# A change to a kernel

A Trainium2 kernel in raw Bass. Each change is traced through the code before it is run; then its result is given, and at the end why.

## The inputs

From the reference program:

~~~python
kernel_name = 'mk_conv_preact_d4_conv_nhwc32_db3b4f'
~~~

The reference program's inputs, by name, type and shape:

~~~text
x: float32 [16, 224, 224, 32]
L0_conv_W: float32 [32, 2]
L0_conv_b: float32 [2]
L1_conv_W: float32 [4, 3, 3, 32, 32]
L1_conv_b: float32 [4, 32]
L2_conv_R_real: float32 [32, 32, 32, 32]
L2_conv_R_imag: float32 [32, 32, 32, 32]
L2_conv_W: float32 [32, 32]
L2_conv_b: float32 [32]
L3_conv_R_real: float32 [32, 32, 32, 32]
L3_conv_R_imag: float32 [32, 32, 32, 32]
L3_conv_W: float32 [32, 32]
L3_conv_b: float32 [32]
~~~

## The kernel

This version passes the check below. Parts that the changes do not touch are left out, as marked.

~~~python
import concourse.bass as bass
from concourse import mybir
from contextlib import ExitStack
import numpy as np
f32 = mybir.dt.float32
bf16 = mybir.dt.bfloat16
i32 = mybir.dt.int32
ALU = mybir.AluOpType
ACT = mybir.ActivationFunctionType
AX = mybir.AxisListType
SIZE = 224
C = 32
P = 128
HR = SIZE // 2
QG = P // C
NBLK = SIZE // QG
BANK = 512
MODES = 32
KP = 2 * MODES
MAXOFF = 28
EPS = 1e-5
NPIX = SIZE * SIZE // QG
RP = SIZE + 4
# ... lines 24 to 26 left out
def constants():
    r = np.arange(SIZE, dtype=np.float64)
    n = np.arange(MODES, dtype=np.float64)
    root = np.sqrt(1.0 / SIZE)
    ang = 2 * np.pi * np.outer(n, r) / SIZE
    wave = np.stack([np.cos(ang), -np.sin(ang)]) * root
    dct = np.cos(np.pi * (r[None, :] + 0.5) * n[:, None] / SIZE)
    dct *= np.where(n == 0, root, np.sqrt(2.0 / SIZE))[:, None]
    dctj = dct.reshape(MODES, 2, HR).transpose(2, 1, 0)
    fwd = wave.reshape(2, 2, 16, SIZE).transpose(1, 0, 2, 3).reshape(KP, SIZE)
    fwdr = np.zeros((4, 4, QG, 4, KP))
    for blk in range(4):
        for l4 in range(4):
            for i in range(QG):
                for g in range(4):
                    l = 16 * blk + 4 * g + l4
                    if l < NBLK:
                        fwdr[blk, l4, i, g] = fwd[:, QG * l + i]
    inv = (wave * np.where(n == 0, 1.0, 2.0)[:, None]).reshape(KP, SIZE)
    invs = np.zeros((KP, 2, QG, 32))
    for t in range(2):
        for lane in range(QG):
            for j in range(28):
                invs[:, t, lane, j] = inv[:, QG * jb_of(7 * t + j // QG, lane) + j % QG]
    rows = np.zeros((QG, 32, 2, KP))
    for i in range(QG):
        for l in range(32):
            rows[i, l, 0] = wave.reshape(KP, SIZE)[:, QG * l + i]
            if l >= SKIP:
                rows[i, l, 1] = wave.reshape(KP, SIZE)[:, QG * (SECOND + l) + i]
# ... lines 57 to 64 left out
    pair = (ch[:, None] // 2 == ch[None, :] // 2) / (2.0 * QG)
    same = (ch[:, None] == ch[None, :]) / float(QG)
    out = {
        "k_fwdr": fwdr.reshape(64, 4, KP), "k_dctj": dctj, "k_dcti": np.tile(dct, (4, 1)),
        "k_invs": np.tile(invs.reshape(KP, 2, P), (2, 1, 1)), "k_rowf": rows.reshape(P, 2, KP),
        "k_colf": cols.reshape(P, 4, KP),
        "k_ident": np.eye(P), "k_pair": pair, "k_same": same,
        "k_rows": np.tile(np.arange(MAXOFF), (P, 1)), "k_cols": QG * np.arange(CMB)[None, :] + (p // C)[:, None],
# ... lines 73 to 100 left out
def shift_conv_forward(nc, NB, x, w1, b1, w0, b0, con, statm, xpad, x2s, spec):
    ctx = ExitStack()
    with Semaphores(nc) as sems, ctx:
# ... lines 104 to 107 left out
        CHQ = 28
        TILES = 16
        UNITS = 14
        SLOTS = UNITS + 2
        LPN = 2 * SIZE
        LW = SIZE + 4
        RING = 4
        OUTS = 2
        PIECES = (0, 4, 7, 11, 14)
        GROUPS = UNITS // 2
        PAIRS = UNITS // 2
        NSPEC = 4
        TN = 16 * 2 * CHQ
        image = [sb(f"image{i}", [P, NPIX]) for i in range(3)]
        sign = [sb(f"sign{i}", [P, (rows + 2) * LW], bf16) for i, rows in enumerate((16, 12))]
        rin = [sb(f"rin{i}", [P, CHQ * C]) for i in range(RING)]
# ... lines 124 to 129 left out
        xsum = sb("xsum", [P, TILES])
        xsq = sb("xsq", [P, TILES])
        nx = sb("nx", [P, 1])
        addsum = sb("addsum", [P, TILES])
# ... lines 134 to 140 left out
        rmask = sb("rmask", [P, 8 * CHQ], bf16)
        cmask = sb("cmask", [P, 2 * CHQ], bf16)
# ... lines 143 to 166 left out
        wps = ctx.enter_context(nc.psum_tensor("A_wps", [P, BANK], f32))
        mps = wps[:, 0:16]
        in_full = [sem(f"in_full{i}") for i in range(RING)]
        tile_turned = sem("tile_turned")
        pad_done = sem("pad_done")
        off_ready = sem("off_ready")
        off_seen = sem("off_seen")
        off_taken = sem("off_taken")
        pe_seen = sem("pe_seen")
        shift_added = sem("shift_added")
        a_full = sem("a_full")
        a_copied = sem("a_copied")
        fix_ready = sem("fix_ready")
        fixed = sem("fixed")
        sign_full = sem("sign_full")
        sign_rest = sem("sign_rest")
        conv_full = sem("conv_full")
        conv_added = sem("conv_added")
        tout_read = sem("tout_read")
        rowspec_full = sem("rowspec_full")
        col_read = sem("col_read")
        spec_full = sem("spec_full")
        spec_sb = sem("spec_sb")
        spec_stored = sem("spec_stored")
        stored = [sem(f"stored{i}") for i in range(3)]
        mean_in = sem("mean_in")
        mean_out = sem("mean_out")
        var_in = sem("var_in")
        var_out = sem("var_out")
        nk_ready = sem("nk_ready")
        junk_done = sem("junk_done")
        nx_ready = sem("nx_ready")
        step = sem("step")
        wload = sem("wload")
        setup = sem("setup")
        block = ctx.enter_context(nc.Block())
        x_pix = x.rearrange("b r q c -> (b r q) c")
        pad_pix = xpad.rearrange("r q c -> (r q) c")
        X_BY = [2, 4, 6, 7, 8, 10, 11, 12, 14, 16, 16, 16, 16, 16, 16, 16]
        S_BY = [1, 2, 3, 4, 5, 6, 7, 8, 9, 10, 12, 14, 16, 16, 16, 16]
        def x_tiles(s):
            return range(X_BY[s - 1] if s else 0, X_BY[s])
        def s_tiles(s):
            return range(S_BY[s - 1] if s else 0, S_BY[s])
        def x_at(k):
            s = [k < by for by in X_BY].index(True)
            return k + (S_BY[s - 1] if s else 0)
        def s_at(k, has_x):
            return k + (X_BY[[k < by for by in S_BY].index(True)] if has_x else 0)
# ... lines 216 to 222 stand in the diff
            place = {}
            for s in range(SLOTS):
                if has_v and 1 <= s <= UNITS:
                    place["y", s - 1] = len(place)
                for k in stat_tiles(s) if has_x else ():
                    for op in ("sum", "square"):
                        place[op, k] = len(place)
            return place
        PLACE = {(v, h): junk_place(v, h) for v in (True, False) for h in (True, False)}
        STEADY = 2 * TILES + UNITS
        def junk_x(b, op):
            if isinstance(b, int) and b <= 1:
                return 2 * TILES * b + PLACE[False, True][op]
            return 4 * TILES + STEADY * (b - 2) + PLACE[True, True][op]
        def junk_y(b, n):
            if isinstance(b, int) and b >= NB - 2:
                return 4 * TILES + STEADY * (NB - 2) + UNITS * (b - NB + 2) + n
            return 4 * TILES + STEADY * b + PLACE[True, True]["y", n]
        def ring_base(b):
            if isinstance(b, int) and b == 0:
                return 0
            return 36 * b - 8
        def ring_o(b, n, half):
            if isinstance(b, int) and b == 0:
                return 2 * n + half
            return (3 + 4 * n if n < 3 else 8 + 2 * n) + half
        def ring_t(k):
            return (0, 1, 2, 5, 6, 9, 10, 13)[k]
        def average_no(b, i):
            if i == 4:
                return 4 * b + (8 if isinstance(b, int) and b == NB - 2 else 10)
            return i if isinstance(b, int) and b == -1 else 4 * b + (4, 5, 7)[i - 1]
        def lps(q):
            return image[q].rearrange("p (l f) -> p l f", f=LPN)
        sg = [piece[:].rearrange("p (l f) -> p l f", f=LW) for piece in sign]
        def piece_of(n):
            return [n < last for last in PIECES[1:]].index(True)
        def tile_view(q, k):
            t, ch = divmod(k, 8)
            lo, hi = (0, 16) if t == 0 else (16, 28)
            return lps(q)[:, lo:hi, 2 * CHQ * ch:2 * CHQ * (ch + 1)]
        @block.sync
        def _(sp):
            sp.wait_ge(setup, 1)
            for g in range(SIZE * C // BANK):
                sp.dma_start(xpad[0:29].rearrange("r q c -> r (q c)")[:, g * BANK:(g + 1) * BANK],
                             zrow).then_inc(pad_done, 16)
# ... lines 270 to 280 stand in the diff
                if isinstance(b, int) and b == 0 and k < 8:
                    load(pad_pix[bass.ds(29 * SIZE - back, P * SIZE), :], k, slot)
                else:
                    load(x_pix[bass.ds(b * (SIZE * SIZE) + (k // 8) * (QG * SECOND * SIZE) - back, P * SIZE), :], k, slot)
            def store_spec(b):
                sp.wait_ge(spec_sb, b + 1)
                sp.sem_inc(off_seen, 1)
                plane = spec[bass.ds(b, 1)].rearrange("o p f -> (o p) f")
                planes = plane.rearrange("(g e c) (m y) -> g e m c y", g=4, e=2, m=16)
                for e in range(2):
                    for g in range(4):
                        sp.dma_start(planes[g, e],
                                     specout[64 * e + 16 * g:64 * e + 16 * g + 16, :].rearrange("m (c y) -> m c y", y=MODES)
                                     ).then_inc(spec_stored, 16)
            for k in range(TILES):
                if k >= RING:
                    sp.wait_ge(tile_turned, k - RING + 1)
                load_x(0, k, k % RING)
            sp.wait_ge(pad_done, 16 * (SIZE * C // BANK + 1))
            def body(b, has_x, has_tail):
                back = None
                for s in range(SLOTS):
                    for k in x_tiles(s) if has_x else ():
                        sp.wait_ge(tile_turned, tile_no(b, x_at(k)) - RING + 1)
                        sp.sem_inc(off_seen, 1)
                        load_x(b + 2, k, x_at(k) % RING)
                    for k in s_tiles(s):
                        if k == 0:
                            sp.wait_ge(off_ready, b + 2)
                            sp.sem_inc(off_seen, 1)
                            dy = sp.value_load(offi[0:1, 0:1], min_val=0, max_val=MAXOFF)
                            dx = sp.value_load(offi[0:1, 1:2], min_val=0, max_val=MAXOFF)
                            back = dy * SIZE + dx
                            sp.sem_inc(off_taken, 1)
                        sp.wait_ge(tile_turned, tile_no(b, s_at(k, has_x)) - RING + 1)
                        sp.sem_inc(off_seen, 1)
                        load_shifted(b + 1, k, s_at(k, has_x) % RING, back)
                    if has_tail and s == 6:
                        store_spec(b - 1)
            body(-1, True, False)
            body(0, True, False)
            with sp.Fori(0, (NB - 4) // 3) as i:
                for k in range(3):
                    body(3 * i + 1 + k, True, True)
            body(NB - 3, True, True)
            body(NB - 2, False, True)
            store_spec(NB - 2)
            store_spec(NB - 1)
            sp.wait_ge(spec_stored, 8 * 16 * NB)
        @block.tensor
        def _(pe):
# ... lines 332 to 342 left out
            def statistics(b, i):
                k = average_no(b, i)
                done = b if i == 4 else b - 1
                if not isinstance(done, int) or done > 0:
                    pe.wait_ge(spec_sb, done)
                if i == 1:
                    average(k, [(mps[:, 2:3], con["k_pair"][:], mv[:, 0:1]), (mps[:, 3:4], con["k_same"][:], mv[:, 0:1])])
                elif i == 2:
                    average(k, [(mps[:, 4:5], con["k_pair"][:], sm[:, 2:3])])
                elif i == 3:
                    average(k, [(mps[:, 6:8], ones[0:C, :], wsc[:])])
                else:
                    average(k, [(mps[:, 8:9], con["k_pair"][:], sm[:, 8:9])])
            def lines(n, s, part, step, tap):
                c = piece_of(n)
                first = 4 * (n - PIECES[c]) + s + 1 + step
                return sg[c % 2][part, first:first + 3:2, 1 + tap:1 + tap + SIZE]
# ... lines 360 to 386 left out
            def turn_back(b, q, n):
                pe.wait_ge(conv_added, UNITS * b + n + 1)
                for half in range(2):
                    seq = ring_base(b) + ring_o(b, n, half)
                    side = ring_o(b, n, half) % 2
                    ring_item(seq)
                    for l in range(4):
                        first = (2 * n + l // 2) * LPN + 2 * HR * half
                        last = nc.tensor.transpose(aps[side][0:HR, l * P:(l + 1) * P],
                                                   image[q][:, first:first + 2 * HR].rearrange("p (j s) -> p s j", s=2)[:, l % 2, :], con["k_ident"][:])
                    last.then_inc(a_full, 1)
            def forward_cols(b, q, p):
                if p % 2 == 0:
                    pe.wait_ge(rowspec_full, b * NSPEC + p // 2)
                pe.wait_ge(a_copied, ring_base(b) + ring_o(b, 2 * p + 1, 1) + 1)
                for half in range(2):
                    for G in (2 * p, 2 * p + 1):
                        g = G % 4
                        last = nc.tensor.matmul(vps[32 * g:32 * g + 32, :], con["k_dctj"][:, half, :],
                                                tout[G % OUTS][:, half, :], start=(half == 0), stop=(half == 1),
                                                skip_group_check=True)
                last.then_inc(tout_read, 1)
            rs = rowspec[:, :, :].rearrange("p n (r c) -> p (n r) c", c=C)
            def turn_spec(b, k, seq):
                if k == 0:
                    pe.wait_ge(rowspec_full, (b + 1) * NSPEC)
                ring_item(seq)
                pe.sem_inc(pe_seen, 1)
                for j in range(4):
                    last = nc.tensor.transpose(aps[k % 2][0:64, j * P:(j + 1) * P], rs[:, :, 16 * (k % 2) + 4 * (k // 2) + j], con["k_ident"][:])
                last.then_inc(a_full, 1)
            def forward_rows(b, k, seq):
                pe.wait_ge(a_copied, seq + 1)
                if k == 0:
                    pe.wait_ge(off_ready, min(b + 3, NB) if isinstance(b, int) else b + 3)
                pe.sem_inc(pe_seen, 1)
                cols = colpart[:].rearrange("p (c g y) -> p g c y", c=4, g=4)
                side = slice(64 * (k % 2), 64 * (k % 2) + 64)
                for g in range(4):
                    last = nc.tensor.matmul(wps[side, P * (k // 2):P * (k // 2 + 1)], con["k_fwdr"][:, g, :], cols[:, g],
                                            start=(g == 0), stop=(g == 3), skip_group_check=True)
                last.then_inc(spec_full if k == 7 else col_read, 1)
            def spectrum(b, k, base):
                if k > 0:
                    forward_rows(b, k - 1, base + ring_t(k - 1))
                if k < 8:
                    turn_spec(b, k, base + ring_t(k))
            for i in (1, 2, 3):
                statistics(-1, i)
            def body(b, q, has_v, has_s, has_x, has_tail):
# ... lines 437 to 447 stand in the diff
                    if has_tail and s < 4:
# ... lines 449 to 456 stand in the diff
                for k in range(3):
                    body(3 * i + 1 + k, (1 + k) % 3, True, True, True, True)
            body(NB - 3, (NB - 3) % 3, True, True, True, True)
            body(NB - 2, (NB - 2) % 3, True, True, False, True)
            body(NB - 1, (NB - 1) % 3, True, False, False, True)
            for k in range(8):
                turn_spec(NB - 1, k, ring_base(NB - 1) + 36 + k)
                if k > 0:
                    forward_rows(NB - 1, k - 1, ring_base(NB - 1) + 36 + k - 1)
            forward_rows(NB - 1, 7, ring_base(NB - 1) + 36 + 7)
        @block.scalar
        def _(act):
            def junk_view(k):
                n = 16 if k < 8 else 12
                return junk[:, 0:n * 2 * CHQ].rearrange("p (l f) -> p l f", l=n)
            def junk_free(number):
                if not isinstance(number, int) or number > 0:
                    act.wait_ge(junk_done, number)
            def sum_x(b, q, k, tile):
                act.wait_ge(tile_turned, tile + 1)
                junk_free(junk_x(b, ("sum", k)))
                nc.scalar.activation(junk_view(k), tile_view(q, k), ACT.Copy, accum_out=xsum[:, k:k + 1]).then_inc(junk_done, 1)
            def square_x(b, q, k):
                if k == 0:
                    act.wait_ge(nx_ready, b + 1)
                junk_free(junk_x(b, ("square", k)))
                nc.scalar.activation(junk_view(k), tile_view(q, k), ACT.Square, bias=nx[:],
                                     accum_out=xsq[:, k:k + 1]).then_inc(junk_done, 1)
            def x_tile(b, q, k, tile):
                sum_x(b, q, k, tile)
                square_x(b, q, k)
            def copy_back(b, q, n):
                for half in range(2):
                    act.wait_ge(a_full, ring_base(b) + ring_o(b, n, half) + 1)
                    if half == 0 and (not isinstance(b, int) or b > 0 or n >= OUTS):
                        act.wait_ge(tout_read, PAIRS * b + n // 2)
                    nc.scalar.activation(tout[n % OUTS][:, half, :], aps[ring_o(b, n, half) % 2][0:HR, :], ACT.Copy).then_inc(a_copied, 1)
            def store(b, q, g):
                act.wait_ge(conv_added, UNITS * b + 2 * g + 2)
                cols = slice(4 * LPN * g, 4 * LPN * (g + 1))
                act.dma_start(x2s[bass.ds(b, 1)].rearrange("o p m -> (o p) m")[:, cols], image[q][:, cols]).then_inc(stored[q], 16)
            def copy_rows(b, n):
                act.wait_ge(tout_read, PAIRS * b + min(2 * n + 2, PAIRS))
                rows = P if n < NSPEC - 1 else 64
                nc.scalar.activation(rowspec[0:rows, n, :], vps[0:rows, :], ACT.Copy).then_inc(rowspec_full, 1)
            def copy_cols(b, k, seq):
                act.wait_ge(a_full, seq + 1)
                if k >= 1:
                    act.wait_ge(col_read, b * 7 + k)
# ... lines 506 to 523 left out
            def lower(b, q):
                act.wait_ge(fix_ready, b + 2)
                for strip in (image[q][:, 0:4 * LPN], lps(q)[:, 4:28, 0:2 * CHQ]):
                    last = nc.scalar.activation(strip, strip, ACT.Identity, bias=nbias[:])
                last.then_inc(fixed, 1)
            for k in range(TILES):
# ... lines 530 to 532 left out
            def body(b, q, has_v, has_s, has_x, has_tail):
                for s in range(SLOTS):
# ... lines 535 to 538 left out
                    if has_v and 1 <= s <= UNITS:
# ... lines 540 to 544 left out
                    if has_x and s == 14:
                        root(b + 1)
                    if has_v and s >= 2 and s % 2 == 0:
                        store(b, q, (s - 2) // 2)
                    if has_v and 1 <= s <= UNITS:
                        square(b, q, s - 1)
                    if has_x and s == 14:
                        lower(b + 1, (q + 2) % 3)
                    if has_v and s in (5, 9, 13):
                        copy_rows(b, (s - 5) // 4)
                    for k in stat_tiles(s) if has_x else ():
# ... lines 556 to 571 left out
        def _(dve):
            at = {"base": 0, "n": 0}
            def link(ins):
                at["n"] += 1
                ins.then_inc(step, 1)
                dve.wait_ge(step, at["base"] + at["n"])
# ... lines 578 to 584 left out
            for g in range(1, QG):
# ... lines 586 to 595 left out
            for i in range(QG):
                rows = slice(32 * i, 32 * i + 32)
                for o in range(max(0, i - 1), min(QG, i + 2)):
                    nc.vector.tensor_copy(cfull[rows, :, 32 * o:32 * o + 32], w4[rows, i - o + 1, :, :])
# ... lines 600 to 603 left out
            def guess(b, q):
                dve.wait_ge(tile_turned, 1 if isinstance(b, int) and b == 0 else tile_no(b - 2, x_at(0)) + 1)
                link(nc.vector.tensor_reduce(sm[:, 30:31], image[q][:, 0:2 * CHQ], AX.X, ALU.add))
                nc.vector.tensor_scalar(nx[:], sm[:, 30:31], -0.5 / CHQ, None, ALU.mult).then_inc(nx_ready, 1)
            def statistics(b, i, q):
                if i == 0:
                    dve.wait_ge(junk_done, junk_x(b + 1, ("square", TILES - 1)) + 1)
# ... lines 611 to 641 left out
                if i == 3:
# ... lines 643 to 655 left out
                    nc.vector.tensor_copy(rmask[:].rearrange("p (l j s) -> p l j s", j=CHQ, s=2),
                                          rm[:].rearrange("p (l s) -> p l s", s=2).unsqueeze(2).to_broadcast([P, 4, CHQ, 2]))
                    link(nc.vector.tensor_copy(cmask[:].rearrange("p (j s) -> p j s", s=2),
                                               cm[:].unsqueeze(2).to_broadcast([P, CHQ, 2])))
            def turn_x(q, k, slot, loaded):
                t, ch = divmod(k, 8)
                dve.wait_ge(in_full[slot], loaded)
                nc.vector.transpose(turned_view(image[q], SECOND * t, ch * CHQ, CHQ),
                                    flat_view(rin[slot][:, :])).then_inc(tile_turned, 1)
            def add_shifted(b, q, k, at_tile):
# ... lines 666 to 668 left out
                if k > 0 or not isinstance(b, int) or b >= 0:
                    dve.wait_ge(shift_added, TILES * (b + 1) + k)
                dve.wait_ge(in_full[at_tile % RING], tile_loaded(b, at_tile))
                nc.vector.transpose(moved[:, :].rearrange("p (l q s) -> p q l s", q=CHQ, s=2),
                                    flat_view(rin[at_tile % RING][:, :])).then_inc(tile_turned, 1)
                dve.wait_ge(tile_turned, tile_no(b, at_tile) + 1)
                m = moved[:, :].rearrange("p (l f) -> p l f", f=2 * CHQ)
                lo = 0 if t == 0 else 4
                if ch == 0:
                    link(nc.vector.scalar_tensor_tensor(out=m[:, lo:16, :], in0=m[:, lo:16, :], scalar=nmean[:],
                                                        in1=cmask[:].unsqueeze(1).to_broadcast([P, 16 - lo, 2 * CHQ]),
                                                        op0=ALU.add, op1=ALU.mult))
                    if t == 0:
                        link(nc.vector.tensor_tensor(moved[:, 0:8 * CHQ], moved[:, 0:8 * CHQ], rmask[:], ALU.mult))
                elif t == 0:
                    link(nc.vector.scalar_tensor_tensor(out=moved[:, 0:8 * CHQ], in0=moved[:, 0:8 * CHQ], scalar=nmean[:],
                                                        in1=rmask[:], op0=ALU.add, op1=ALU.mult))
                dst = tile_view(q, k)
                nc.vector.scalar_tensor_tensor(out=dst, in0=m[:, lo:16, :], scalar=lin[:, 0:1], in1=dst, op0=ALU.mult,
                                               op1=ALU.add, accum_out=addsum[:, k:k + 1]).then_inc(shift_added, 1)
            def add_conv(b, q, n):
                if n + 1 in PIECES[1:4]:
                    dve.wait_ge(sign_rest, 3 * b + piece_of(n + 1))
                dve.wait_ge(conv_full, UNITS * b + n + 1)
                dst = image[q][:, 2 * LPN * n:2 * LPN * (n + 1)].rearrange("p (f s) -> p s f", s=2)
                nc.vector.scalar_tensor_tensor(out=dst, in0=cps[n % 2][:, :, 0:LPN], scalar=cbias[q][:], in1=dst,
                                               op0=ALU.add, op1=ALU.add,
                                               accum_out=convsum[q][:, n:n + 1]).then_inc(conv_added, 1)
            def center(b):
                dve.wait_ge(shift_added, TILES * (b + 2))
                link(nc.vector.tensor_reduce(sm[:, 8:9], addsum[:], AX.X, ALU.add))
                dve.sem_inc(mean_in, 1)
            def centered(b, q):
                dve.wait_ge(mean_out, average_no(b, 4) + 1)
                link(nc.vector.tensor_scalar(m1[:], mps[:, 8:9], 1.0 / NPIX, None, ALU.mult))
                nc.vector.scalar_tensor_tensor(out=nk[q][:], in0=m1[:], scalar=-1.0, in1=cbias[q][:],
                                               op0=ALU.mult, op1=ALU.subtract).then_inc(nk_ready, 1)
            def signs(q, c, parts=(0, 1)):
                rows, lines = sg[c % 2], lps(q).rearrange("p l (j s) -> p l s j", s=2)
                lo, hi = 2 * PIECES[c], 2 * PIECES[c + 1]
                for edge, lp, s in ((0, lo - 1, 1), (2 * (hi - lo) + 1, hi, 0)) if 0 in parts else ():
                    if 0 <= lp < 2 * UNITS:
                        nc.vector.tensor_scalar(rows[:, edge, 2:2 + SIZE], lines[:, lp, s, :], m1[:], 2.0, ALU.is_ge, ALU.mult)
                    else:
                        nc.vector.memset(rows[:, edge, 2:2 + SIZE], 1.0)
                for s in parts:
                    last = nc.vector.tensor_scalar(rows[:, 1 + s:1 + s + 2 * (hi - lo):2, 2:2 + SIZE], lines[:, lo:hi, s, :],
                                                   m1[:], 2.0, ALU.is_ge, ALU.mult)
                if 1 in parts:
                    last.then_inc(sign_full if c == 0 else sign_rest, 1)
            def image_statistics(b, q):
                dve.wait_ge(conv_added, (b + 1) * UNITS)
                dve.wait_ge(junk_done, junk_y(b, UNITS - 1) + 1)
                link(nc.vector.tensor_reduce(sm[:, 20:21], convsum[q][:], AX.X, ALU.add))
                link(nc.vector.tensor_reduce(sm[:, 21:22], convsq[q][:], AX.X, ALU.add))
                mean = statm[:, bass.ds(b, 1), 0:1].rearrange("p o s -> p (o s)")
                var = statm[:, bass.ds(b, 1), 1:2].rearrange("p o s -> p (o s)")
                link(nc.vector.tensor_scalar(sm[:, 22:23], sm[:, 20:21], 1.0 / NPIX, None, ALU.mult))
                nc.vector.tensor_copy(mean, sm[:, 22:23])
                link(nc.vector.tensor_scalar(sm[:, 23:24], sm[:, 22:23], nk[q][:], None, ALU.add))
                link(nc.vector.tensor_scalar(sm[:, 24:25], sm[:, 23:24], sm[:, 23:24], None, ALU.mult))
                link(nc.vector.scalar_tensor_tensor(out=sm[:, 25:26], in0=sm[:, 21:22], scalar=1.0 / NPIX, in1=sm[:, 24:25],
                                                    op0=ALU.mult, op1=ALU.subtract))
                nc.vector.tensor_copy(var, sm[:, 25:26])
# ... lines 733 to 739 stand in the diff
                statistics(-1, i, 0)
            def body(b, q, third, has_v, has_s, has_x, has_tail):
                nxt, far = (q + 1) % 3, (q + 2) % 3
                for s in range(SLOTS):
                    if has_v and 0 < s < UNITS:
                        add_conv(b, q, s)
                    if has_tail and s == 3:
                        image_statistics(b - 1, far)
                    if has_x and s in (11, 12):
                        statistics(b + 1, s - 11, far)
                    for k in x_tiles(s) if has_x else ():
                        if k == 0 and has_tail:
                            dve.wait_ge(stored[far], 16 * GROUPS * (third + 1))
                            dve.wait_ge(junk_done, junk_y(b - 1, UNITS - 1) + 1)
                            dve.wait_ge(a_copied, ring_base(b))
                        if k >= 8:
                            dve.wait_ge(junk_done, junk_x(b + 2, ("square", k - 8)) + 1)
                        turn_x(far, k, x_at(k) % RING, tile_loaded(b, x_at(k)))
                        if k == 0:
                            guess(b + 2, far)
                    if has_v and s == 0:
                        add_conv(b, q, s)
                    if has_v and s in (3, 4, 6, 7):
                        signs(q, 2 if s < 5 else 3, (s % 3,) if s < 5 else (s - 6,))
                    for k in s_tiles(s) if has_s else ():
# ... lines 765 to 776 stand in the diff
                        statistics(b + 1, 4, far)
                    if has_s and s == 14:
                        signs(nxt, 1)
                    if has_x and s == 15:
                        statistics(b + 1, 3, far)
            body(-1, 2, None, False, True, True, False)
            body(0, 0, None, True, True, True, False)
            PER = 42
            start = at["n"]
            with dve.Fori(0, (NB - 4) // 3) as i:
                for k in range(3):
                    at["base"], at["n"] = start + (3 * i + k) * PER, 0
                    body(3 * i + 1 + k, (1 + k) % 3, i, True, True, True, True)
                    assert at["n"] == PER, at["n"]
            at["base"], at["n"] = start + (NB - 4) * PER, 0
            body(NB - 3, (NB - 3) % 3, (NB - 4) // 3, True, True, True, True)
            body(NB - 2, (NB - 2) % 3, (NB - 3) // 3, True, True, False, True)
            body(NB - 1, (NB - 1) % 3, (NB - 2) // 3, True, False, False, True)
            image_statistics(NB - 1, (NB - 1) % 3)
        @block.gpsimd
        def _(pool):
            for g in range(QG):
                pool.dma_start(wraw[32 * g:32 * g + 32, :, :, :],
                               w1.rearrange("m h w i o -> i m (h w) o")).then_inc(wload, 16)
            pool.dma_start(braw[:, :, :], b1[:, None, :].to_broadcast([4, QG, C])).then_inc(wload, 16)
            pool.dma_start(w0s[:], w0).then_inc(wload, 16)
            pool.dma_start(b0s[:], b0[None, :].to_broadcast([P, 2])).then_inc(wload, 16)
def mix_modes(nc, NB, rre, rim, wt, bb, con, statm, gscale, spec, mixed, tag):
    ctx = ExitStack()
    with Semaphores(nc) as sems, ctx:
        def sb(name, shape, dt=f32):
            return ctx.enter_context(nc.sbuf_tensor("M" + tag + name, shape, dt))
        def sem(name):
            return sems.new("M" + tag + name)
        CH = 4
        CHUNKS = 16 // CH
        CM = CH * MODES
        WB = 3
        raw = sb("raw", [P, NB, BANK])
        moving = sb("moving", [P, BANK, 2 * NB])
        wmode = [sb(f"wmode{i}", [P, 2 * C, CM]) for i in range(WB)]
        final = wmode[0][:, :, :].rearrange("p i m -> p (i m)").rearrange("p (b m) -> p b m", m=BANK)
        work = sb("work", [P, 6, NB])
        wts = sb("wts", [C, C])
        bcol = sb("bcol", [C, 1])
        wb = sb("wb", [C, NB])
        epst = sb("epst", [P, 1])
        ps = [ctx.enter_context(nc.psum_tensor(f"M{tag}ps{i}", [P, BANK], f32)) for i in range(4)]
        sps = ctx.enter_context(nc.psum_tensor(f"M{tag}sps", [P, BANK], f32))
# ... lines 826 to 842 left out
        def scale(engine, b):
            for high in range(2):
                rows = slice(64 * high, 64 * high + 64)
                last = engine(moving[rows, :, high * NB + b], raw[rows, b, :], gscale[rows, b:b + 1])
# ... lines 847 to 850 left out
        def _(sp):
            def load_weights(k):
                for high in range(2):
                    for po, src in enumerate((rre, rim)):
                        rows = src[:, :, 16 * high + CH * k:16 * high + CH * (k + 1), :]
                        sp.dma_start(wmode[k % WB][64 * high:64 * high + 32, 32 * po:32 * po + 32, :],
                                     rows.rearrange("i j a b -> j i (a b)")).then_inc(w_full[k % WB], 16)
# ... lines 858 to 944 left out
        def _(dve):
            at = [0]
            def link(ins):
                at[0] += 1
                ins.then_inc(step, 1)
                dve.wait_ge(step, at[0])
# ... lines 951 to 983 left out
            link(nc.vector.scalar_tensor_tensor(out=moving[0:32, 0, 0:NB], in0=work[0:32, 1, :], scalar=float(SIZE),
# ... lines 985 to 989 left out
            link(nc.vector.tensor_scalar(wb[:], sps[0:C, 2 * NB:3 * NB], bcol[:], float(SIZE), ALU.add, ALU.mult))
# ... lines 991 to 995 left out
def turned_view(t, j0, q0, wide):
    return t[:, j0 * SIZE:(j0 + 32) * SIZE].rearrange("p (l q s) -> p q l s", q=SIZE, s=2)[:, q0:q0 + wide, :, :]
def flat_view(t):
    return t.rearrange("p (q l s) -> p q l s", l=C // 2, s=2)
def block_columns(t, lane, s):
    return t[:, lane, s * SIZE:(s + 1) * SIZE]
def third_layer(nc, NB, tag, wt, con, gscale, mixed, src, dst, statm, spec):
    ctx = ExitStack()
    with Semaphores(nc) as sems, ctx:
# ... lines 1005 to 1008 left out
        GROUPS = NBLK // 8
# ... lines 1010 to 1012 left out
        EVN = 4 * SIZE
# ... lines 1014 to 1027 left out
        in_full = [[sem(f"in_full{i}_{k}") for k in range(GROUPS)] for i in range(2)]
# ... lines 1029 to 1042 left out
        for k in range(GROUPS):
            PLACES += [("add", 2 * k), ("add", 2 * k + 1),
                       ("rows", k) if k < 4 else (("cols", 0), ("inv", 0), ("inv", 1))[k - 4]]
        PLACE = {what: at for at, what in enumerate(PLACES)}
# ... lines 1047 to 1067 left out
        def slot(par, what):
            return ring[(2 * par + PLACE[what]) % 4]
        @block.sync
        def _(sp):
            def load_mixed(b, par):
                sp.dma_start(vbuf[par][:], mixed[bass.ds(b, 1)].rearrange("o p m -> (o p) m")).then_inc(v_full[par], 16)
            def load(b, par, k):
                cols = slice(2 * EVN * k, 2 * EVN * (k + 1))
                sp.dma_start(im[par][:, cols], src[bass.ds(b, 1)].rearrange("o p m -> (o p) m")[:, cols]).then_inc(in_full[par][k], 16)
# ... lines 1077 to 1080 left out
            def body(b, par, first, last_image):
                if not first and not last_image:
# ... lines 1083 to 1092 left out
                if not first:
# ... lines 1094 to 1107 left out
        def _(pe):
            def slot_free(b, par, what):
# ... lines 1110 to 1112 left out
                return slot(par, what)
# ... lines 1114 to 1129 left out
            def forward_cols(bank, turned):
                pe.wait_ge(slot_taken, turned + 1)
                for p in range(POUT):
                    k = P if p < 3 else 64
                    for h in range(2):
                        last = nc.tensor.matmul(bank[64 * h:64 * h + 64, 0, :], con["k_colf"][0:k, p, :],
                                                gbuf[p][0:k, BANK * h:BANK * h + BANK], start=(p == 0), stop=(p == POUT - 1),
                                                skip_group_check=True)
                last.then_inc(slot_full, 1)
# ... lines 1139 to 1141 left out
            def body(b, par, first, last_image):
                for k in range(GROUPS):
                    if k == 0:
                        pe.wait_ge(w_ready, b + 1)
                    pe.wait_ge(in_full[par][k], (b - par) * 8 + 16)
                    for lane in range(4):
# ... lines 1148 to 1150 left out
                        nc.tensor.matmul(slot(par, ("add", e))[:, lane % 2, 0:2 * SIZE], wnorm[par][:],
                                         im[par][:, EVN * e:EVN * (e + 1)].rearrange("p (m s) -> p s m", s=2)[:, lane % 2, :],
                                         start=True, stop=False, skip_group_check=True)
                    for s in range(2):
# ... lines 1155 to 1157 left out
                        for lane in range(4):
                            rows = slice(32 * lane, 32 * lane + 32)
                            bank = slot(par, ("add", 2 * k + lane // 2))
                            last = nc.tensor.matmul(block_columns(bank, lane % 2, s),
                                                    ubuf[par][rows, t, QG * m:QG * m + QG, :],
                                                    con["k_dcti"][rows, :], start=False, stop=(s == 1), skip_group_check=True)
                            if s == 1 and lane % 2 == 1:
                                last.then_inc(slot_full, 1)
                    if not first and k < 4:
                        forward_rows(b - 1, k, slot_free(b, par, ("rows", k)))
                    if not first and k == 4:
                        forward_cols(slot_free(b, par, ("cols", 0)), number(b, ("rows", 3)))
# ... lines 1170 to 1185 left out
            forward_cols(ring[2], TAIL + 3)
        @block.scalar
        def _(act):
# ... lines 1189 to 1192 left out
            def body(b, par, first):
                for e in range(EV):
# ... lines 1195 to 1197 left out
                    if not first or e >= 2:
# ... lines 1199 to 1211 left out
        def _(dve):
            at = {"base": 0, "n": 0}
            def link(ins):
                at["n"] += 1
                ins.then_inc(step, 1)
                dve.wait_ge(step, at["base"] + at["n"])
            nc.vector.memset(wblk[:], 0.0).then_inc(setup, 1)
            dve.wait_ge(setup, 1)
            dve.wait_ge(wload, 16 * QG)
# ... lines 1221 to 1242 left out
            def add(b, par, e):
# ... lines 1244 to 1246 left out
                nc.vector.scalar_tensor_tensor(out=here, in0=slot(par, ("add", e))[:, :, 0:2 * SIZE], scalar=0.0, in1=here,
# ... lines 1248 to 1252 left out
            def statistics(b, par):
                at["base"], at["n"] = 4 * b, 0
                dve.wait_ge(sq_done, (b + 1) * EV)
                nc.vector.tensor_reduce(sm[:, 0:1], sums[par][:], AX.X, ALU.add)
                link(nc.vector.tensor_reduce(sm[:, 1:2], sqs[par][:], AX.X, ALU.add))
                mean = statm[:, bass.ds(b, 1), 0:1].rearrange("p o s -> p (o s)")
                var = statm[:, bass.ds(b, 1), 1:2].rearrange("p o s -> p (o s)")
                nc.vector.tensor_scalar(mean, sm[:, 0:1], 1.0 / NPIX, None, ALU.mult)
                link(nc.vector.tensor_scalar(sm[:, 2:3], sm[:, 0:1], 1.0 / NPIX, nk[par][:], ALU.mult, ALU.add))
                link(nc.vector.tensor_tensor(sm[:, 3:4], sm[:, 2:3], sm[:, 2:3], ALU.mult))
                link(nc.vector.scalar_tensor_tensor(out=var, in0=sm[:, 1:2], scalar=1.0 / NPIX, in1=sm[:, 3:4],
                                                    op0=ALU.mult, op1=ALU.subtract))
# ... lines 1265 to 1267 left out
            def body(b, par, first, last_image):
                def numbered(what):
                    return number(b, what), slot(par, what)
                if not first:
                    turn_out(b - 1, 1 - par, 0, 0)
                    turn_out(b - 1, 1 - par, 0, 1)
                for e in range(EV):
                    add(b, par, e)
                    if not first:
                        if e in (0, 1):
                            turn_out(b - 1, 1 - par, 1, e)
                        if e == 2:
                            statistics(b - 1, 1 - par)
# ... lines 1281 to 1291 left out
                    if not first:
                        if e in (1, 3, 5, 7):
                            turn_rows(e // 2, *numbered(("rows", e // 2)))
# ... lines 1295 to 1307 left out
            statistics(NB - 1, 1)
            turn_spec(NB - 1, TAIL + POUT, ring[2])
        @block.gpsimd
        def _(pool):
            pool.wait_ge(setup, 1)
            for g in range(QG):
                pool.dma_start(wblk[32 * g:32 * g + 32, 32 * g:32 * g + 32], wt).then_inc(wload, 16)
def last_layer(nc, NB, tag, wt, con, gscale, mixed, src, dst):
    ctx = ExitStack()
    with Semaphores(nc) as sems, ctx:
# ... lines 1318 to 1321 left out
        GROUPS = NBLK // 8
        EV = 2 * GROUPS
        EVN = 4 * SIZE
        GRP = 8 * SIZE
        PIECEQ = 64
        PIECES = 4
# ... lines 1328 to 1336 left out
        in_full = [[sem(f"in_full{i}_{k}") for k in range(GROUPS)] for i in range(2)]
# ... lines 1338 to 1352 left out
        def slot(place):
            return ring[(2 + place) % 4]
        @block.sync
        def _(sp):
            def load_mixed(b, par):
                sp.dma_start(vbuf[par][:], mixed[bass.ds(b, 1)].rearrange("o p m -> (o p) m")).then_inc(v_full[par], 16)
            def load(b, par, k):
                sp.dma_start(im[par][:, GRP * k:GRP * (k + 1)],
                             src[bass.ds(b, 1)].rearrange("o p m -> (o p) m")[:, GRP * k:GRP * (k + 1)]).then_inc(in_full[par][k], 16)
# ... lines 1362 to 1383 left out
        def _(pe):
            def slot_free(b, place):
# ... lines 1386 to 1390 left out
                return slot(place)
# ... lines 1392 to 1399 left out
            def body(b, par, last_image):
                pe.wait_ge(w_ready, b + 1)
                for k in range(GROUPS):
                    pe.wait_ge(in_full[par][k], (b - par) * 8 + 16)
                    for lane in range(4):
# ... lines 1405 to 1407 left out
                        nc.tensor.matmul(slot(add_place(e))[:, lane % 2, 0:2 * SIZE], wnorm[par][:],
                                         im[par][:, EVN * e:EVN * (e + 1)].rearrange("p (m s) -> p s m", s=2)[:, lane % 2, :],
                                         start=True, stop=False, skip_group_check=True)
                    for s in range(2):
# ... lines 1412 to 1414 left out
                        for lane in range(4):
                            rows = slice(32 * lane, 32 * lane + 32)
                            bank = slot(add_place(2 * k + lane // 2))
                            last = nc.tensor.matmul(block_columns(bank, lane % 2, s),
                                                    ubuf[par][rows, t, QG * m:QG * m + QG, :],
                                                    con["k_dcti"][rows, :], start=False, stop=(s == 1), skip_group_check=True)
# ... lines 1421 to 1434 left out
        def _(act):
            def store(b, t, p):
                act.wait_ge(rout_full, OUTS * b + PIECES * t + p + 1)
                wide, low = (PIECEQ if p < 3 else 32) * C, SKIP * t
                rows = dst[bass.ds(b, 1), P * t:P if t == 0 else SIZE].rearrange("o (l i) q c -> i (o l) (q c)", i=QG)
                for i in range(QG):
                    act.dma_start(rows[i][:, p * PIECEQ * C:p * PIECEQ * C + wide],
# ... lines 1442 to 1446 left out
            for p in range(PIECES):
                act.wait_ge(stored[p], NB * 2 * QG * 16)
        @block.vector
        def _(dve):
            nc.vector.memset(wblk[:], 0.0).then_inc(setup, 1)
            dve.wait_ge(setup, 1)
            dve.wait_ge(wload, 16 * QG)
# ... lines 1454 to 1460 left out
            def turn_out(b, par, t, p):
                if p == 0:
                    dve.wait_ge(slot_taken, number(b, add_place(7 if t == 0 else EV - 1)) + 1)
                if t == 1 or not isinstance(b, int) or b > 0:
                    dve.wait_ge(stored[p], 16 * QG * (2 * b + t))
# ... lines 1466 to 1468 left out
            def add(b, par, e):
                dve.wait_ge(slot_full, number(b, add_place(e)) + 1)
                here = im[par][:, EVN * e:EVN * (e + 1)].rearrange("p (m s) -> p s m", s=2)
                nc.vector.scalar_tensor_tensor(out=here, in0=slot(add_place(e))[:, :, 0:2 * SIZE], scalar=0.0, in1=here,
# ... lines 1473 to 1476 left out
            def body(b, par, first, last_image):
                for e in range(EV):
                    add(b, par, e)
                    if e % 2 == 0 and e < 8 and not first:
# ... lines 1481 to 1483 left out
                    if not last_image:
                        if e == 5:
                            scale_weights(b + 1, 1 - par)
                        if e in (5, 7):
                            t = (e - 5) // 2
                            turn_u(1 - par, t, number(b, inv_place(t)), slot(inv_place(t)))
# ... lines 1490 to 1499 left out
        def _(pool):
            pool.wait_ge(setup, 1)
            for g in range(QG):
                pool.dma_start(wblk[32 * g:32 * g + 32, 32 * g:32 * g + 32], wt).then_inc(wload, 16)
def program(nc, ins, consts, out):
    NB = ins["x"].shape[0]
    ctx = ExitStack()
    with ctx:
# ... lines 1508 to 1511 left out
        xpad = nc.dram_tensor("xpad", [29 + P, SIZE, C], f32).ap()
# ... lines 1513 to 1553 left out
~~~

## The check

Each version is built for the chip and then run in the instruction-level simulator with its race detector on. The run must end, and the outputs must be finite and agree with the reference within bounds. A version can fail by a data race, a semaphore race, a deadlock, NaN or inf, wrong values, a read of memory that it has not written, or a refusal by the build. The simulator fills memory that was never written with NaN and refuses most reads of bytes that still belong to an earlier tile. The race detector takes semaphore waits and drains, with what follows from them, as order. Queue order serves between TensorE's matmuls and transposes, except in the row-tile case below; on another engine it does not order a compute instruction's write after an earlier compute instruction's read, whatever the distance. It also counts as data races, when nothing orders them, two engines on one PSUM bank and 32-partition quadrant, reads included; two matmuls from different row tiles of one tiling mode into one bank and quadrant; and two Pool instructions in which different Q7 cores both read or both write the same 16 partitions, the cores being counted from each operand's start partition. A wait on an engine's compute instruction covers its earlier compute instructions. Most reads of SBUF or PSUM bytes last written under another tensor's name are refused, padding included.

## Change 1, to the kernel above

~~~diff
--- before.py
+++ after.py
@@ -216,7 +216,7 @@
         def tile_no(b, at):
             return TILES + 2 * TILES * (b + 1) + at
         def tile_loaded(b, at):
-            return 64 * (2 * TILES // RING * b + 3 * TILES // RING + at // RING + 1)
+            return 16 * (2 * TILES // RING * b + 3 * TILES // RING + at // RING + 1)
         def stat_tiles(s):
             return x_tiles(s - 1) if s else range(0)
         def junk_place(has_v, has_x):
@@ -270,11 +270,9 @@
             sp.dma_start(xpad[29:29 + P].rearrange("r q c -> r (q c)"),
                          x[0, 0:P].rearrange("r q c -> r (q c)")).then_inc(pad_done, 16)
             def load(flat, k, slot):
-                rows = flat.rearrange("(l f) c -> l (f c)", l=32)
-                for i in range(QG):
-                    first = i * SIZE + (k % 8) * CHQ
-                    sp.dma_start(rin[slot][32 * i:32 * i + 32, :],
-                                 rows[:, first * C:(first + CHQ) * C]).then_inc(in_full[slot], 16)
+                rows = flat.rearrange("(l i q) c -> i l (q c)", i=QG, q=SIZE)
+                first = (k % 8) * CHQ
+                sp.dma_start(rin[slot][:, :], rows[:, :, first * C:(first + CHQ) * C]).then_inc(in_full[slot], 16)
             def load_x(b, k, slot):
                 load(x_pix[bass.ds(b * (SIZE * SIZE) + (k // 8) * (QG * SECOND * SIZE), P * SIZE), :], k, slot)
             def load_shifted(b, k, slot, back):
@@ -437,11 +435,9 @@
                 for s in range(SLOTS):
                     if has_v and s < UNITS:
                         conv(b, s)
-                    if has_v and has_s and s == 0:
-                        statistics(b, 3)
                     if has_tail and s < 5:
                         spectrum(b - 1, 2 * s, ring_base(b))
-                    if has_v and s >= 3 and s % 2 == 1:
+                    if has_v and s in (3, 5, 7, 9, 11):
                         forward_cols(b, q, (s - 3) // 2)
                     if has_v and 1 <= s <= UNITS:
                         turn_back(b, q, s - 1)
@@ -449,8 +445,14 @@
                         spectrum(b - 1, 2 * s + 1, ring_base(b))
                     if has_x and s in (12, 13):
                         statistics(b + 1, s - 11)
+                    if has_v and s == 13:
+                        forward_cols(b, q, 5)
                     if has_s and s == 13:
                         statistics(b, 4)
+                    if has_v and s == 15:
+                        forward_cols(b, q, 6)
+                    if has_x and s == 15:
+                        statistics(b + 1, 3)
             body(-1, 2, False, True, True, False)
             body(0, 0, True, True, True, False)
             with pe.Fori(0, (NB - 4) // 3) as i:
@@ -733,7 +735,7 @@
             for k in range(TILES):
                 if k >= 8:
                     dve.wait_ge(junk_done, junk_x(0, ("square", k - 8)) + 1)
-                turn_x(0, k, k % RING, 64 * (k // RING + 1))
+                turn_x(0, k, k % RING, 16 * (k // RING + 1))
                 if k == 0:
                     guess(0, 0)
             for i in (0, 1, 2, 4, 3):
@@ -765,12 +767,12 @@
                         add_shifted(b, nxt, k, s_at(k, has_x))
                     if has_s and s == 12:
                         center(b)
+                    if has_x and s == 13:
+                        statistics(b + 1, 2, far)
                     if has_s and s == 13:
                         if has_v:
                             dve.wait_ge(sign_rest, 3 * (b + 1))
                         centered(b, nxt)
-                    if has_x and s == 13:
-                        statistics(b + 1, 2, far)
                     if has_s and s == 13:
                         signs(nxt, 0)
                     if has_x and s == 13:
~~~

### Trace

1. The hunks in order:
 - `tile_loaded`: factor 64 becomes 16, for waits on `in_full[slot]`.
 - SP `load`: four DMAs into `rin[slot]` become one, with the source viewed as `i l (q c)`.
 - PE `body`: `statistics(b, 3)` leaves s=0, and `forward_cols` in the early place is limited to s 3 to 11.
 - PE `body` later: `forward_cols(b, q, 5)` goes after `statistics(b + 1, 2)`. `forward_cols(b, q, 6)` and then `statistics(b + 1, 3)` go at s=15.
 - DVE prelude: wait factor 64 becomes 16.
 - DVE s=13: `statistics(b + 1, 2, far)` now precedes `centered(b, nxt)`. Both concern `mps`, which is `wps[:, 0:16]`.

2. Load geometry. The source has P*SIZE = 28672 pixels, and (l i q) is 32*4*224 = 28672. For a given i and l the slice is 28*32 = 896 contiguous floats. The destination is 128 partitions by 896 floats. The old destination partition was 32*i + l, and [4, 32, 896] flattened against [128, 896] gives the same. Dimension 0 of the SBUF side carries the partitions, as the Trainium skill's DMA page requires. The ranks differ (3 against 2) with equal element counts. Whether the builder minds is not printed, so no fault rests on it.

3. Load counts. Each tile now adds 16. Prelude k=0..3 waits 16, and k=12..15 waits 64. For body -1 at=0, `tile_loaded` is 16*(-8+12+0+1) = 80, the fifth fill of slot 0. At=31 gives 16*(4+7+1) = 192, the twelfth fill. Body 0 at=0 gives 16*13 = 208. A reload waits for `tile_turned` of the tile four back, so one DMA per slot is in flight and the full increment marks landed data. The counts hold.

4. Does the moved third statistic keep the average numbering? For body b: `statistics(b + 1, 1)` is 4b+8, `(b + 1, 2)` is 4b+9, `(b, 4)` is 4b+10 and `(b + 1, 3)` is 4b+11. Body -1 issues 4, 5, 6, 7 after prelude 1, 2, 3. Body NB-3 ends at 4(NB-2)+7, and body NB-2 uses 4(NB-2)+8 by the special case. The set of first arguments of the third statistic is unchanged: has_x bodies give 0 to NB-2. Numbering closes.

5. Can the next spectrum overwrite `mps[:, 6:8]` before DVE reads it? `forward_rows(b, 0)` runs in body b+1 and waits `off_ready` at b+3. By SP's count, image b's offsets are number b+2, so this is image b+1's offset result, derived from the third average. That wait is untouched.

6. Deadlock through `forward_cols` 5. At PE s=13 `turn_back(12)` needs the ring places of n=11 copied. `copy_back(11)` needs `tout_read` 7b+5, met by p=4 at s=11. PE then takes the second average, needing DVE's s=12 work, which itself needs the first average of PE s=12. `forward_cols(5)` follows and needs only the copies of n=11. `copy_back(12)` and `copy_rows(b, 2)` need 7b+6 and are released by it. No cycle appears in the printed order.

7. Deadlock at s=15. `forward_cols(6)` needs `rowspec_full` 4b+3 from `copy_rows(b, 2)` and the copies of n=13, which need 7b+6. The third average then needs the DVE's `statistics(b + 1, 4)` at s=13, which may need ACT `root(b + 1)` at s=14. ACT does not wait there for `forward_cols(6)` in any printed line. The `spec_sb` wait of value b comes from spectrum b-1, issued by s=4. It closes.

8. DVE order at s=13. The old sequence was `centered`, whose first line waits `mean_out` at 4b+11, so PE's fourth average had finished. Only then did `statistics(b + 1, 2)` take the second average from `mps[:, 4:5]`. The new sequence takes `mps[:, 4:5]` first. Question: what keeps PE's matmul into `mps[:, 8:9]` away during that read?

9. PE side of that question. After the second average come `forward_cols(b, q, 5)` and `statistics(b, 4)`. The latter may wait `spec_sb` b, long satisfied, and then calls `average(4b+10, ...)`. Its operand `sm[:, 8:9]` is announced by `dve.sem_inc(mean_in, 1)` in `center(b)`, at DVE s=12. That increment precedes the new early `statistics(b + 1, 2)`. `forward_cols(5)` waits on `a_copied` from ACT, also nothing after the DVE read. The body of `average` is left out, but the numbering of step 4 implies that its input is the `mean_in` sent for that number. Waiting on a later one would not match the send order.

10. First trip, body -1: DVE s=12 runs the statistics part 1, whose send feeds average 5, then `center(-1)`, whose send feeds average 6. PE runs average 5 into column 4 and, having no `forward_cols`, goes straight to average 6 into column 8. DVE, released by average 5, reads column 4 in `statistics(0, 2)`. Both touch the `A_wps` bank in all four quadrants, as `k_pair` is P wide. The columns differ, yet the PSUM page of the Trainium skill says disjoint columns of one bank and quadrant still collide between engines. A middle body has the same pair, with only `forward_cols(5)` between; the last has_x body, NB-3, too.

11. Could the omitted lines 611 to 641 wait for number 4b+11 before reading? That would make the swap harmless, but the natural wait for part 2 is its own average, number 4b+9 complete. The prelude has no fourth PE average, so part 2 there reads right after its own average. The old order supplied the missing wait through `centered`.

12. Other effects of the swap: `link` count per body stays 42, and m1 is still written before `signs(nxt, 0)`. The riskiest item is the bank overlap. It arises in body -1, before any output, and should be reported as a data race between PE's write and DVE's read of `A_wps`. The rank mismatch of the DMA and the hidden wait remain smaller doubts.

Verdict before the run: it fails with a data race (chance of passing: 24 in 100).

### Result

The version failed with a data race.

~~~text
PsumBankConflict: PSUM bank conflict (core 0): DVE READ(A_wps) and the earlier PE WRITE(A_wps) both use PSUM bank 7, partitions 0-31, and nothing orders them: the earlier instruction is PE instruction #10 and engine DVE is only synchronized with PE instructions through #9.
Prior Instruction I-2034 :  PE Matmult wait:S[A_mean_in]>=6 out=[dt.float32@A_wps_set+8:[[512, 128], [1, 1]]] in=[dt.float32@A_sm_set+8:[[32, 128], [1, 1]], dt.float32@a_k_pair_set:[[128, 128], [1, 128]]] start_tensor_calc=True stop_tensor_calc=True tile_size=(128, 128) tile_position=(0, 0)  update:S[A_mean_out]++1
Current Instruction I-9423 : DVE TensorCopy wait:S[A_mean_out]>=6 out=[dt.float32@A_sm_set+3:[[32, 128], [1, 1]]] in=[dt.float32@A_wps_set+4:[[512, 128], [1, 1]]]  update:S[A_step]++1
~~~

## Trying a fix

Step 10 found it: PE #10 (`A_wps_set+8`, `A_mean_in>=6`) is average 6; the DVE read of `A_wps_set+4` waits only `A_mean_out>=6`, average 5. The read needs count 7, which `centered` already waits for, so the swap's placement of `statistics(b + 1, 2, far)` must be reversed.

~~~diff
--- before.py
+++ after.py
@@ -768,10 +768,10 @@
                     if has_s and s == 12:
                         center(b)
-                    if has_x and s == 13:
-                        statistics(b + 1, 2, far)
                     if has_s and s == 13:
                         if has_v:
                             dve.wait_ge(sign_rest, 3 * (b + 1))
                         centered(b, nxt)
+                    if has_x and s == 13:
+                        statistics(b + 1, 2, far)
                     if has_s and s == 13:
                         signs(nxt, 0)
~~~

`centered` waits for `mean_out` at 4b+11, so the fourth average has left the bank before column 4 is read. The third average likely waits for a `mean_in` sent after that read. PE's fourth average needs only sends from DVE s=12, so no cycle appears, and the 42 links per body stay. The remaining risk is a fault that the early stop hid, in the single DMA per tile or in the third average at s=15. Chance of passing: 87 in 100.

The patched version passed the check.

The pass confirms that `centered` ahead of the read closes the race; the patched version was not run on a chip. The patch cures the fault, and gives up the swap and any overlap of that read with the fourth average. The load and PE hunks passed only together. The forecast's "needs only sends from DVE s=12" is false for a middle body: `forward_cols(b, q, 5)` first waits for ACT's `a_copied`. The guess at the third average's wait rests on left-out lines and stays unproven. The try's "must be reversed" is too strong: a wait for `mean_out` at 4b+11 ahead of the early read would order the pair too.

## Why change 1 failed

The deciding rule is in the check, and the Trainium skill's PSUM page agrees: two engines conflict per bank and quadrant, not per address. Before the change, `centered` protected the read by its place in the DVE order. A chip would be harmed too when the two accesses overlap in time: that page gives an error and wrong read data on a same-bank pair, even at disjoint columns.

The trace in hindsight. Steps 8 to 10 decided it, with the right pair, columns and body.

Step 5 is false: "image b's offsets are number b+2, so this is image b+1's". Body b waits `off_ready` at b+2 before `load_shifted(b + 1, ...)`, so image b has number b+1, and b+3 belongs to image b+2. Its conclusion stands, since that result follows the third average of `statistics(b + 1, 3)`.

Steps 9 and 11 rested on left-out lines. The message settles step 11: the read has no wait for the fourth average.

The doubt about the DMA's ranks, steps 2 and 12, is settled for this check: the patched version keeps that load. It also keeps the PE moves of steps 6 and 7, so they caused no deadlock there.

To carry over. When engine work that reads a small PSUM result is moved ahead of a wait on a later result in the same bank and quadrant, list which matmuls its own remaining wait covers and which later one the already sent increments let PE start, whatever the columns.
